# A change to a kernel

A Trainium2 kernel in raw Bass. Each change is traced through the code before it is run; then its result is given, and at the end why.

## The inputs

The reference program's inputs, by name, type and shape:

~~~text
L0_attn_hidden_states: float32 [8, 256, 256]
L0_attn_w_qa: float32 [192, 256]
L0_attn_q_a_ln_w: float32 [192]
L0_attn_w_qb: float32 [3072, 192]
L0_attn_w_kva: float32 [128, 256]
L0_attn_kv_a_ln_w: float32 [64]
L0_attn_w_kvb: float32 [4096, 64]
L0_attn_w_o: float32 [256, 2048]
L0_ffn_gate_w: float32 [8, 256]
L0_ffn_shared_wg: float32 [352, 256]
L0_ffn_shared_wu: float32 [352, 256]
L0_ffn_shared_wd: float32 [256, 352]
L0_ffn_exp_wg: float32 [8, 176, 256]
L0_ffn_exp_wu: float32 [8, 176, 256]
L0_ffn_exp_wd: float32 [8, 256, 176]
~~~

## The kernel

This version passes the check below. Parts that the changes do not touch are left out, as marked.

~~~python
from contextlib import ExitStack
import numpy as np
import concourse.bass as bass
from concourse import mybir
F32 = mybir.dt.float32
F32R = mybir.dt.float32r
I32 = mybir.dt.int32
U32 = mybir.dt.uint32
ALU = mybir.AluOpType
ACT = mybir.ActivationFunctionType
AX = mybir.AxisListType
P = 128
HID = 256
KH = HID // P
NSEQ, SEQ = 8, 256
TPS = SEQ // P
NT = NSEQ * TPS
NE, EFF, SFF = 8, 176, 352
TOPK, TOPK_SCALE = 2, 2.5
NH, QLR, KVL, DN, DR, DV = 16, 192, 64, 128, 64, 128
HG = 4
NHG = NH // HG
NUNIT = 3
SM_SCALE = float(DN + DR) ** -0.5
LN_EPS, RMS_EPS = 1e-5, 1e-6
QA = QLR + KVL + DR
REG = NT * P + P
NS = NT * TOPK + NE - 1
ROWS = NE * REG + (NE - 1) * P
ROW = HID + 2 * NE
# ... lines 31 to 39 stand in the diff
    SMALL[_n] = (NSMALL, _w)
    NSMALL += _w
# ... lines 42 to 48 left out
class Link:
    def __init__(self, eng, sem):
        self.eng, self.sem, self.n = eng, sem, 0
# ... lines 52 to 54 left out
    def __call__(self, ins):
        self.n += 1
        ins.then_inc(self.sem, 1)
        self.eng.wait_ge(self.sem, self.base + self.n)
def build(nc, d, out):
    with ExitStack() as ctx:
        def sb(name, shape, dt=F32, c=ctx):
            return c.enter_context(nc.sbuf_tensor(name, shape, dt))
        def sem(name):
            return ctx.enter_context(nc.semaphore(name))
        x = sb("x", [P, NT, HID])
        gs_h = sb("gs_h", [P, KH, NE + 2 * SFF], F32R)
        gs_l = sb("gs_l", [P, KH, NE + 2 * SFF], F32R)
# ... lines 68 to 75 left out
        before = sb("before", [P, P], F32R)
# ... lines 77 to 82 left out
        first_row, index, tiles_at, steps, token = (
# ... lines 84 to 105 left out
        xh = [sb(f"xh{i}", [P, KH, P], F32R) for i in range(2)]
        xl = [sb(f"xl{i}", [P, KH, P], F32R) for i in range(2)]
        fold = ExitStack()
        we_raw = sb("we_raw", [P, KH, NE, 2 * EFF], c=fold)
# ... lines 110 to 115 stand in the diff
        wvo_h = sb("wvo_h", [P, NH // 2, HID], F32R)
        wvo_l = sb("wvo_l", [P, NH // 2, HID], F32R)
        apart = ExitStack()
        xn2 = sb("xn2", [P, 2, HID], c=apart)
        qa = sb("qa", [P, 2, QA], c=apart)
# ... lines 121 to 129 left out
        nmax = sb("nmax", [P, NUNIT, HG], c=apart)
        rsum = sb("rsum", [P, NUNIT, HG], c=apart)
        rcp = sb("rcp", [P, NUNIT, HG], c=apart)
# ... lines 133 to 135 left out
        tl = [sb(f"tl{i}", [P, 3, 2, P], F32R, c=apart) for i in range(2)]
        rt2 = sb("rt2", [P, 2, HG, DR], c=apart)
# ... lines 138 to 143 stand in the diff
        web_2 = sb("web_2", [P, NE, HID], F32R)
        tile_bufs = ExitStack()
        xs = sb("xs", [P, NXS, ROW], c=tile_bufs)
        rxh = sb("rxh", [P, 2, KH, P], F32R, c=tile_bufs)
        rxl = sb("rxl", [P, 2, KH, P], F32R, c=tile_bufs)
# ... lines 149 to 163 left out
        late = ExitStack()
# ... lines 165 to 186 left out
        gs_raw = sb("gs_raw", [P, KH, NE + 2 * SFF], c=first_raws)
        wsd_raw = sb("wsd_raw", [P, 3, HID], c=first_raws)
        wqa_raw = sb("wqa_raw", [P, KH, QA], c=first_raws)
        first_raws.close()
        hid_b = sb("hid_b", [P, NT - 7, SFF])
        silu = sb("silu", [P, 2, SFF])
# ... lines 193 to 195 left out
        mv = sb("mv", [P, NT, 2])
        ve = sb("ve", [P, NT])
# ... lines 198 to 205 stand in the diff
        cnt = sb("cnt", [P, 6, NE])
        oh = sb("oh", [P, NT, TOPK, NE])
# ... lines 208 to 225 left out
        B = [ctx.enter_context(nc.psum_tensor(f"B{i}", [P, 512], F32)) for i in range(8)]
        xs_d = nc.dram_tensor("xs_d", [ROWS, ROW], F32, kind="Internal").ap()
        yt_d = nc.dram_tensor("yt_d", [YROWS, HID], F32, kind="Internal").ap()
# ... lines 229 to 234 stand in the diff
        sp_c = sem("sp_c")
        sp_c2 = sem("sp_c2")
        sp_sd = sem("sp_sd")
        sp_qa = sem("sp_qa")
        sp_wa = sem("sp_wa")
        sp_wb = sem("sp_wb")
        sp_we = {n: sem(f"sp_w{n}") for n in ("e00", "e01", "e10", "e11")}
        sp_keep = sem("sp_keep")
# ... lines 243 to 250 left out
        sp_yk = [sem(f"sp_yk{i}") for i in range(3)]
        sp_pad = sem("sp_pad")
# ... lines 253 to 259 stand in the diff
        v_zero = sem("v_zero")
        v_st = sem("v_st")
        g_pow = sem("g_pow")
        g_rs = sem("g_rs")
        a_xn = sem("a_xn")
# ... lines 265 to 273 stand in the diff
        v_gt = sem("v_gt")
# ... lines 275 to 338 left out
        a_t = sem("a_t")
        t_o = sem("t_o")
        a_o = sem("a_o")
# ... lines 342 to 357 stand in the diff
            if name in ("gate", "up"):
                c = GATE if name == "gate" else UP
                return gs_raw[:, :, c], gs_h[:, :, c], gs_l[:, :, c]
            if name == "qa":
                return wqa_raw[:, :, :], wqa_h[:, :, :], wqa_l[:, :, :]
            if name == "wa":
                return wea_raw[:, :, :], wea_h[:, :, :], wea_l[:, :, :]
            if name == "wb":
                return web_raw[:, :, :], web_1[:, :, :], web_2[:, :, :]
            k, half = int(name[1]), slice(4 * int(name[2]), 4 * int(name[2]) + 4)
# ... lines 368 to 373 stand in the diff
            i = (t - 2 * TPS) % 3
            return (yg_kv[:, i, :] if i < 2 else yg_first[:, :]), sp_yk[i]
        def split3(mm, out_, lh, ll, rh, rl, start, stop, **kw):
            mm(out_, lh, rh, start=start, stop=False, **kw)
            mm(out_, lh, rl, start=False, stop=False, **kw)
            return mm(out_, ll, rh, start=False, stop=stop, **kw)
# ... lines 380 to 382 left out
        def pairs(eng, first, last, body):
            body(first, first % 2, True, False)
            with eng.Fori(first + 1, last - 1, 2) as i:
                body(i, (first + 1) % 2, False, False)
                body(i + 1, first % 2, False, False)
            body(last, last % 2, False, True)
        @block.sync
        def _(sp):
            def load(t_, name, s_):
                sp.dma_start(t_[tuple(slice(None) for _ in t_.shape)], d[name]).then_inc(s_, 16)
# ... lines 393 to 424 stand in the diff
                hs = slice(4 * q, 4 * q + 4)
# ... lines 426 to 433 left out
            assert len(raw_parts) == NRAW
            def ffn(f):
# ... lines 436 to 442 stand in the diff
                for e in range(NE):
                    row = sp.value_load(pad_r[0:1, e:e + 1], min_val=0, max_val=NE * REG - P)
                    sp.dma_start(xs_d[bass.ds(row, P), :], d["padrows"]).then_inc(sp_pad, 16)
                sp.wait_ge(v_tab, f + 1)
                sp.wait_ge(sp_pad, 16 * NE * (f + 1))
                sp.wait_ge(g_sc, 16 * TOPK * NT * (f + 1))
                if f == 0:
                    sp.wait_ge(sp_tail, 16)
                for s in range(NS):
                    row = sp.value_load(tab_r[0:1, s:s + 1], min_val=0, max_val=ROWS - P)
                    if s >= NXS:
                        sp.wait_ge(t_rx, S0 + s - NXS + 1)
                        sp.wait_ge(v_ws, S0 + s - NXS + 1)
                    sp.dma_start(xs[:, s % NXS, :], xs_d[bass.ds(row, P), :]).then_inc(sp_xs[s % NXS], 16)
                    if f == 0 and 0 <= s - 8 < NRAW:
                        if s == 8:
# ... lines 459 to 464 stand in the diff
            ffn(0)
            sp.wait_ge(v_aw, 2)
            for t in range(NT):
                if t == 2 * TPS:
                    sp.wait_ge(t_w, 4)
                if t >= 2 * TPS + 3:
                    sp.wait_ge(v_c, t - 2)
                place, s_ = first_outputs(t)
                sp.dma_start(place, yt_v[:, t, :]).then_inc(s_, 16)
                if t in (1, 3):
                    half = t // 2
                    hs = slice(8 * half, 8 * half + 8)
                    sp.dma_start(wo_raw[:, hs, :], d["wo"][:, hs, :]).then_inc(sp_a2[half], 16)
            ffn(1)
            def load_output(t):
                sp.dma_start(yg[:, t % NYG, :], yt_v[:, t, :]).then_inc(sp_yg[t % NYG], 16)
            for t in range(NYG):
                load_output(t)
            for t in range(NT):
                if t % 2:
                    sp.wait_ge(g_c, t // 2 + 1)
                else:
                    sp.wait_ge(v_c, NT + t // 2 + 1)
                if t + NYG < NT:
                    load_output(t + NYG)
                sp.dma_start(out_v[:, t:t + 1, :], x[:, t:t + 1, :]).then_inc(sp_out, 16)
            sp.wait_ge(sp_out, 16 * NT)
        @block.tensor
        def _(pe):
            mm, tr = nc.tensor.matmul, nc.tensor.transpose
            def xt(f, t):
                T = f * NT + t
                pe.wait_ge(a_xn, T + 1)
                if T >= 2:
                    pe.wait_ge(v_xl, T - 1)
# ... lines 500 to 515 stand in the diff
                T0, S0, R0 = f * NT, f * NS, f * len(BATCHES)
                def rank(b):
                    a, z = BATCHES[b]
                    pe.wait_ge(v_mem, R0 + b + 1)
                    if f == 1 and b == 0:
                        pe.wait_ge(v_ux, NSEQ)
                    if b:
                        pe.wait_ge(v_slot, R0 + b)
                    mm(B[5][:, 0:NE * (z - a)], before[:, :], member[:, a:z, :].rearrange("p t e -> p (t e)"),
                       start=True, stop=False)
                    for t in range(z - 1):
                        c = max(a, t + 1)
                        last = mm(B[5][:, NE * (c - a):NE * (z - a)], ones[:, :],
                                  member[:, t, :].unsqueeze(1).broadcast_to([P, z - c, NE]), start=False, stop=t == z - 2)
                    last.then_inc(t_rank, 1)
                def count():
                    pe.wait_ge(v_mems, f + 1)
                    mm(B[6][:, 0:NE], ones[:, :].bitcast(F32), members[:, :], start=True, stop=True).then_inc(t_count, 1)
                HT = (4, 7)
                def ht(t):
                    pe.wait_ge(v_h, T0 + t + 1)
                    if t >= 2:
                        pe.wait_ge(v_hl, T0 + t - 1)
                    elif t == 0:
                        pe.wait_ge(v_zero, f + 1)
# ... lines 541 to 543 left out
                def down(t, after):
                    pe.wait_ge(v_hl, T0 + t + 1)
                    if f == 0 and t == 0:
                        low_done(pe, "sd")
                    if after:
                        pe.wait_ge(v_x, T0 + t - 1)
                    for i, (c, w) in enumerate(SHARED_CHUNKS):
# ... lines 551 to 568 stand in the diff
                    if t + 1 < n:
                        ht(t + 1)
# ... lines 571 to 579 stand in the diff
                    if s >= 2:
                        pe.wait_ge(v_rx, S0 + s - 1)
                    for k in range(KH):
# ... lines 583 to 586 left out
                def rup(s):
# ... lines 588 to 591 left out
                    elif s == 0:
                        pe.wait_ge(v_x, T0 + n)
# ... lines 594 to 607 left out
                def rdown(s):
# ... lines 609 to 621 left out
                    mm(y, hb, of(web_2, s), start=False, stop=True).then_inc(t_ry, 1)
# ... lines 623 to 655 left out
            def attention():
# ... lines 657 to 755 left out
                def sequence(b, par, first, last):
                    for gi in range(NHG):
# ... lines 758 to 792 left out
                        if first and gi == 0:
# ... lines 794 to 796 left out
                pairs(pe, 0, NSEQ - 1, sequence)
# ... lines 798 to 804 stand in the diff
            ffn(1)
        @block.scalar
# ... lines 807 to 823 stand in the diff
                        copy(wsd_h[0:w, 2, :], wsd_raw[0:w, 2, :]).then_inc(a_wh, 1)
                    else:
                        raw, hi, _ = weight(name)
                        copy(hi, raw).then_inc(a_wh, 1)
                def normalise(t):
                    act.wait_ge(g_rs, f * NT // 2 + t // 2 + 1)
                    fn(xn[:, t, 0:HID], x[:, t, :], ACT.Identity, bias=nmr[:, t:t + 1],
                       scale=rstd[:, t:t + 1]).then_inc(a_xn, 1)
                def gated(t):
# ... lines 833 to 875 stand in the diff
                        act.wait_ge(t_ru, S0 + s - 1)
                    copy(rxh[:, s % 2, :, :],
                         B[6 + s % 2][:, 0:HID].rearrange("p (k n) -> p k n", k=KH)).then_inc(a_rx, 1)
                def rgated(s):
# ... lines 880 to 882 left out
                    fn(rsilu[:, s % 2, :], B[s % 2][:, 0:EFF], ACT.Silu).then_inc(a_rs, 1)
                def high_rhidden(s):
# ... lines 885 to 887 left out
                    copy(rhh[:, s % 2, :], B[2 + s % 2][:, 0:2 * P]).then_inc(a_rt, 1)
                def weighted(s):
# ... lines 890 to 893 left out
                    fn(yb[:, s % NY, :], B[4 + s % 2][:, 0:HID], ACT.Copy, scale=sel[:, s % 4, 0:1]).then_inc(a_ry, 1)
# ... lines 895 to 897 left out
                for s in range(NS + 1):
# ... lines 899 to 906 left out
                    if f == 0 and s in (31, 33):
# ... lines 908 to 910 left out
                        fn(w[:, :, KVL:P], (rot1_raw, rot2_raw)[g][:, :, :], ACT.Copy,
                           scale=qs2[:, g:g + 1]).then_inc(a_w, 1)
# ... lines 913 to 915 left out
            def attention():
                def high_x(b):
                    for j in range(2):
                        act.wait_ge(t_ax, 2 * b + j + 1)
                        copy(xh[j][:, :, :], B[6 + j][:, 0:HID].rearrange("p (k n) -> p k n", k=KH)).then_inc(a_ax, 1)
                def copy_latents(b):
                    for j in range(2):
                        act.wait_ge(t_qa, 2 * b + j + 1)
                        copy(qa[:, j, :], B[6 + j][:, 0:QA]).then_inc(a_qa, 1)
# ... lines 925 to 956 left out
                def copy_probs(c, u):
                    act.wait_ge(t_t, 3 * c + u + 1)
                    bank = B[PROB_BANK[u]][:, :].rearrange("p (h n) -> p h n", h=HG)
# ... lines 960 to 969 left out
                def normalise_ahead(b):
                    act.wait_ge(g_rs, b + NT // 2 + 1)
                    for j in range(TPS):
                        fn(xn[:, TPS * b + j, 0:HID], x[:, TPS * b + j, :], ACT.Identity, bias=fnmr[:, j:j + 1],
                           scale=frstd[:, j:j + 1]).then_inc(a_xn, 1)
                def high_query_weights(c):
                    w = (wq1_h, wq2)[c][:, :].rearrange("p (h n) -> p h n", h=NH)
                    for i in range(2):
                        act.wait_ge(t_w, 2 * c + i + 1)
                        fn(w[:, 8 * i:8 * i + 8, 0:KVL], B[2 * c + i][:, :].rearrange("p (h n) -> p h n", h=8), ACT.Copy,
                           scale=qs2[:, c:c + 1]).then_inc(a_w, 1)
                def high_output_weights(q):
                    act.wait_ge(t_w, 5 + q)
                    fn(wvo_h[:, 2 * q:2 * q + 2, :], B[WVO_BANK[q]][:, :].rearrange("p (r n) -> p r n", r=2), ACT.Copy,
                       scale=kvln2[:, 0:1]).then_inc(a_w, 1)
# ... lines 985 to 1034 left out
        def _(dve):
# ... lines 1036 to 1038 left out
            def minus(out_, a, hi):
                return V.tensor_tensor(out_, a, hi.bitcast(F32), ALU.subtract)
            def low_part(w_l, w_h, src, scale, n):
                dve.wait_ge(a_w, n)
                V.scalar_tensor_tensor(w_l, src, scale, w_h.bitcast(F32), ALU.mult, ALU.subtract).then_inc(v_aw, 1)
            def low_query_weights(c, part):
                r = slice(0, P) if c == 0 else slice(64, P)
                hi = (wq1_h, wq2)[c][:, :].rearrange("p (h n) -> p h n", h=NH)[r]
                lo = (wq1_l, wq2)[c][:, :].rearrange("p (h n) -> p h n", h=NH)[r]
                if part == 2:
                    cs, hs, src, n = slice(KVL, P), slice(0, NH), (rot1_raw, rot2_raw)[c][r], c + 1
                else:
                    cs, hs, n = slice(0, KVL), slice(8 * part, 8 * part + 8), 2 * c + part + 3
# ... lines 1052 to 1063 stand in the diff
                    y = yg[:, t % NYG, :]
                    dve.wait_ge(sp_yg[t % NYG], 16 * (t // NYG + 1))
                else:
                    y, s_ = first_outputs(t)
                    dve.wait_ge(s_, 16 * (1 if t < 2 * TPS else (t - 2 * TPS) // 3 + 1))
# ... lines 1069 to 1071 left out
            def ffn(f):
                T0, S0, R0 = f * NT, f * NS, f * len(BATCHES)
# ... lines 1074 to 1089 left out
                def middle(t):
                    dve.wait_ge(t_u, T0 + t + 1)
                    dve.wait_ge(a_sl, T0 + t + 1)
                    V.tensor_tensor(hid(t), silu[:, t % 2, :], B[2 + t % 2][:, 0:SFF], ALU.mult).then_inc(v_h, 1)
                def low_weights(name):
                    high_done(dve, name)
                    if name == "sd":
                        w = SHARED_CHUNKS[2][1]
                        minus(wsd_l[:, 0:2, :], wsd_raw[:, 0:2, :], wsd_h[:, 0:2, :])
                        minus(wsd_l[0:w, 2, :], wsd_raw[0:w, 2, :], wsd_h[0:w, 2, :]).then_inc(v_wl, 1)
                    else:
                        raw, hi, lo = weight(name)
                        minus(lo, raw, hi).then_inc(v_wl, 1)
# ... lines 1103 to 1105 left out
                def sigmoid(b):
                    a, z, n = span(b)
                    dve.wait_ge(a_en, R0 + b + 1)
                    link(V.tensor_scalar(sg[:, a:z, :], en[:, a:z, :], 1.0, None, ALU.add))
                    link(V.reciprocal(sg[:, a:z, :], sg[:, a:z, :]))
                def compare(b):
                    a, z, n = span(b)
                    other = sg[:, a:z, :].unsqueeze(2).broadcast_to([P, n, NE, NE])
                    own = sg[:, a:z, :].unsqueeze(3).broadcast_to([P, n, NE, NE])
                    link(V.tensor_tensor(cge[:, 0:n, :, :], other, own, ALU.is_ge))
                    V.tensor_tensor(cgt[:, 0:n, :, :], other, own, ALU.is_gt).then_inc(v_gt, 1)
                def ties(b):
                    a, z, n = span(b)
                    ge = cge[:, 0:n, :, :]
                    link(V.tensor_tensor(ge, ge, tri8.unsqueeze(1).broadcast_to([P, n, NE, NE]), ALU.mult))
                    dve.wait_ge(v_gt, R0 + b + 1)
                    link(V.tensor_tensor(ge, ge, cgt[:, 0:n, :, :], ALU.max))
                def counted(b):
                    a, z, n = span(b)
                    link(V.tensor_reduce(cnt[:, 0:n, :], cge[:, 0:n, :, :], AX.X, ALU.add))
                    V.tensor_scalar(member[:, a:z, :], cnt[:, 0:n, :], float(TOPK), None, ALU.is_lt).then_inc(v_mem, 1)
                def chosen(b):
                    a, z, n = span(b)
                    c_, m_ = cnt[:, 0:n, :], sg[:, a:z, :]
                    link(V.scalar_tensor_tensor(m_, c_, float(TOPK), m_, ALU.is_lt, ALU.mult))
                    V.tensor_tensor(oh[:, a:z, :, :], c_.unsqueeze(2).broadcast_to([P, n, TOPK, NE]),
                                    pick.unsqueeze(1).broadcast_to([P, n, TOPK, NE]), ALU.is_equal)
                    link(V.tensor_reduce(den[:, 0, 0:n], m_, AX.X, ALU.add))
                def weights_of_picks(b):
                    a, z, n = span(b)
                    link(V.tensor_scalar(den[:, 1, 0:n], den[:, 0, 0:n], 1e-20, None, ALU.add))
                    V.tensor_tensor(xn[:, a:z, HID + NE:ROW], oh[:, a:z, 1, :],
                                    token[:, a:z].unsqueeze(2).broadcast_to([P, n, NE]), ALU.add)
                    link(V.reciprocal(den[:, 2, 0:n], den[:, 1, 0:n]))
                    link(V.scalar_tensor_tensor(xn[:, a:z, HID:HID + NE], sg[:, a:z, :], 0.5 * TOPK_SCALE,
                                                den[:, 2, 0:n].unsqueeze(2).broadcast_to([P, n, NE]), ALU.mult, ALU.mult))
                def positions(b):
                    a, z, n = span(b)
                    dve.wait_ge(t_rank, R0 + b + 1)
                    link(V.tensor_tensor(pos[:, 0:n, :], B[5][:, 0:NE * n].rearrange("p (t e) -> p t e", t=n),
                                         first_row.unsqueeze(1).broadcast_to([P, n, NE]), ALU.add))
                    link(V.tensor_tensor(ohp[:, 0:n, :, :], oh[:, a:z, :, :],
                                         pos[:, 0:n, :].unsqueeze(2).broadcast_to([P, n, TOPK, NE]), ALU.mult))
                def slots(b):
                    a, z, n = span(b)
                    link(V.tensor_reduce(slotf[:, 0:n, :], ohp[:, 0:n, :, :], AX.X, ALU.add))
                    V.tensor_copy(slot[:, a:z, :], slotf[:, 0:n, :]).then_inc(v_slot, 1)
                def all_members():
                    dve.wait_ge(v_mem, R0 + len(BATCHES))
                    V.tensor_reduce(members[:, :], member[:, :, :].bitcast(F32).rearrange("p t e -> p e t"), AX.X,
                                    ALU.add).then_inc(v_mems, 1)
# ... lines 1157 to 1181 left out
                def low_hidden(t):
                    dve.wait_ge(a_hh, T0 + t + 1)
                    if t >= 2:
                        dve.wait_ge(t_dn, T0 + t - 1)
                    minus(htl[:, t % 2, :, :], B[(4, 7)[t % 2]][:, 0:3 * P].rearrange("p (c n) -> p c n", c=3),
                          hth[:, t % 2, :, :]).then_inc(v_hl, 1)
                def add_down(t):
# ... lines 1189 to 1200 stand in the diff
                    V.tensor_scalar(before[:, :], mask[:, :], -1.0, None, ALU.is_lt)
                    V.tensor_scalar(ones[:, :], mask[:, :], 1.0, None, ALU.is_lt)
                for t in range(NT):
                    if t + 1 < NT:
                        low_xt(f, t + 1)
                    if f == 0 and t < 4:
# ... lines 1207 to 1270 stand in the diff
                        dve.wait_ge(t_ru, S0 + s - 1)
                    minus(rxl[:, s % 2, :, :], B[6 + s % 2][:, 0:HID].rearrange("p (k n) -> p k n", k=KH),
# ... lines 1273 to 1301 left out
                for s in range(NS + 1):
# ... lines 1303 to 1309 left out
                    if f == 0 and s == 30:
                        dve.wait_ge(sp_a1, NRAW * 16)
# ... lines 1312 to 1331 left out
            def attention():
# ... lines 1333 to 1357 left out
                def rotate_key(b):
                    dve.wait_ge(a_qa, 2 * b + 2)
                    half = DR // 2
# ... lines 1361 to 1381 left out
                def rotate_queries(c):
                    half = DR // 2
# ... lines 1384 to 1393 left out
                def low_queries(c):
                    dve.wait_ge(a_qt, 2 * c + 2)
                    minus(qtl[:, :, :], B[7][:, :].rearrange("p (h n) -> p h n", h=HG), qth[:, :, :]).then_inc(v_qt, 1)
                def maxima(c, u):
                    dve.wait_ge(t_s, 3 * c + u + 1)
                    nh = 4 if u == 0 else 2
                    s_ = B[u][:, :].rearrange("p (h n) -> p h n", h=nh)
                    diag = s_ if u == 0 else s_[:, :, P:SEQ]
                    link(V.tensor_tensor(diag, diag, mask[:, :].unsqueeze(1).broadcast_to([P, nh, P]), ALU.add))
                    V.tensor_reduce(nmax[:, u, 0:nh], s_, AX.X, ALU.max, negate=True).then_inc(v_m, 1)
# ... lines 1404 to 1427 left out
                def add_to_x(b):
                    dve.wait_ge(t_p, NHG * b + NHG)
# ... lines 1430 to 1433 left out
                low_query_weights(0, 1)
                combine(0, 0)
# ... lines 1436 to 1442 stand in the diff
                normalise(0)
# ... lines 1444 to 1508 left out
            dve.wait_ge(v_ux, NSEQ)
            ffn(1)
        @block.gpsimd
        def _(pool):
            G = nc.gpsimd
            def ffn(f):
                T0, S0, R0 = f * NT, f * NS, f * len(BATCHES)
                def rstd_of(i):
                    ts = slice(2 * i, 2 * i + 2)
                    pool.wait_ge(v_st, f * NT // 2 + i + 1)
# ... lines 1519 to 1528 stand in the diff
                    pool.wait_ge(a_xn, T0 + z)
                    for t in range(a, z):
                        for j in range(TOPK):
# ... lines 1532 to 1554 stand in the diff
                last.then_inc(g_pad, 1)
                for s in range(NS):
# ... lines 1557 to 1559 left out
                    G.tensor_copy(dest[:, s % 4:s % 4 + 1], sel[:, s % 4, 1:2]).then_inc(g_dest, 1)
# ... lines 1561 to 1575 left out
            def attention():
                def rstd_of(b):
                    pool.wait_ge(v_ast, b + 1)
                    G.tensor_tensor(arstd[:, :], ave[:, :], mhalf[:, 0:2], ALU.pow).then_inc(g_ars, 1)
                def rstd_ahead(b):
                    pool.wait_ge(v_st, b + NT // 2 + 1)
                    pool.wait_ge(a_xn, TPS * b + NT)
                    G.tensor_tensor(frstd[:, :], fve[:, :], mhalf[:, 0:2], ALU.pow).then_inc(g_pow, 1)
                    pool.wait_ge(g_pow, b + NT // 2 + 1)
                    G.tensor_tensor(fnmr[:, :], fnm[:, :], frstd[:, :], ALU.mult).then_inc(g_rs, 1)
# ... lines 1586 to 1589 left out
                def add_rotation(c):
                    for j in range(2):
                        pool.wait_ge(v_q, 2 * c + j + 1)
                        G.tensor_tensor(qsb[:, j, :, KVL:P], qsb[:, j, :, KVL:P], rt2[:, j, :, :], ALU.add).then_inc(g_q, 1)
# ... lines 1594 to 1622 left out
def kernel(**inputs):
# ... lines 1624 to 1633 left out
    web = np.zeros((P, NE, HID), np.float32)
# ... lines 1635 to 1677 left out
~~~

## The check

Each version is built for the chip and then run in the instruction-level simulator with its race detector on. The run must end, and the outputs must be finite and agree with the reference within bounds. A version can fail by a data race, a semaphore race, a deadlock, NaN or inf, wrong values, a read of memory that it has not written, or a refusal by the build. The simulator fills memory that was never written with NaN and refuses most reads of bytes that still belong to an earlier tile.

## Change 1, to the kernel above

~~~diff
--- before.py
+++ after.py
@@ -31,9 +31,10 @@
 SHARED_CHUNKS = [(0, P), (P, P), (2 * P, SFF - 2 * P)]
 EA, EB = P, EFF - P
 BATCHES = [(0, 5), (5, 11), (11, 16)]
-DOWNS_FIRST = [NT, 10]
+DOWNS_FIRST = [NT, 8]
 NXS, NY, NYG = 4, 3, 8
 NRAW = 14
+NKEEP = 16
 SMALL, NSMALL = {}, 0
 for _n, _w in (("tri8", NE * NE), ("upto8", NE * NE), ("pick", TOPK * NE), ("first_row", NE), ("index", NE),
                ("tiles_at", NT), ("steps", NS), ("token", NT)):
@@ -110,6 +111,10 @@
         wea_raw = sb("wea_raw", [P, NE, HID], c=fold)
         web_raw = sb("web_raw", [P, NE, HID], c=fold)
         fold.close()
+        turned = ExitStack()
+        xh_2 = sb("xh_2", [P, NT, KH, P], F32R, c=turned)
+        xl_2 = sb("xl_2", [P, NT, KH, P], F32R, c=turned)
+        turned.close()
         wq1_h = sb("wq1_h", [P, NH * P], F32R)
         wq1_l = sb("wq1_l", [P, NH * P], F32R)
         wq2 = sb("wq2", [P, NH * P], F32R)
@@ -138,6 +143,11 @@
         kt0 = [sb(f"kt0{i}", [P, P], c=apart) for i in range(2)]
         qt0 = sb("qt0", [P, HG, P], c=apart)
         apart.close()
+        turned = ExitStack()
+        xh_1 = sb("xh_1", [P, NT, KH, P], F32R, c=turned)
+        xl_1 = sb("xl_1", [P, NT, KH, P], F32R, c=turned)
+        turned.close()
+        xh_all, xl_all = (xh_1, xh_2), (xl_1, xl_2)
         wea_h = sb("wea_h", [P, NE, HID], F32R)
         wea_l = sb("wea_l", [P, NE, HID], F32R)
         web_1 = sb("web_1", [P, NE, HID], F32R)
@@ -198,8 +208,7 @@
         nm = sb("nm", [P, NT])
         rstd = sb("rstd", [P, NT])
         nmr = sb("nmr", [P, NT])
-        lg = sb("lg", [P, NT, NE])
-        en = lg
+        en = sb("en", [P, NT, NE])
         sg = sb("sg", [P, NT, NE])
         cgt = sb("cgt", [P, 6, NE, NE])
         cge = sb("cge", [P, 6, NE, NE])
@@ -229,6 +238,7 @@
         keep_d = nc.dram_tensor("keep_d", [P, 4, NE, HID], F32, kind="Internal").ap()
         sp_x0 = sem("sp_x0")
         sp_gs = sem("sp_gs")
+        sp_gu = sem("sp_gu")
         sp_x1 = sem("sp_x1")
         sp_x2 = sem("sp_x2")
         sp_id = sem("sp_id")
@@ -253,7 +263,6 @@
         sp_out = sem("sp_out")
         a_wh = sem("a_wh")
         v_wl = sem("v_wl")
-        g_wl = sem("g_wl")
         v_one = sem("v_one")
         v_link = sem("v_link")
         v_turn = sem("v_turn")
@@ -265,9 +274,9 @@
         t_xt = sem("t_xt")
         a_xh = sem("a_xh")
         v_xl = sem("v_xl")
+        t_l = sem("t_l")
         t_g = sem("t_g")
         t_u = sem("t_u")
-        a_lg = sem("a_lg")
         a_sl = sem("a_sl")
         v_h = sem("v_h")
         a_en = sem("a_en")
@@ -342,16 +351,11 @@
         v_o = sem("v_o")
         t_p = sem("t_p")
         v_ux = sem("v_ux")
-        HIGH = ["gate", "up", "e10", "e11", "wb", "sd", "e01", "qa", "e00", "wa"]
-        LOW_V = ["gate", "up", "sd", "qa", "e00", "wa"]
-        LOW_G = ["e10", "e11", "wb", "e01"]
+        HIGH = ["gate", "up", "sd", "e10", "qa", "e11", "e00", "e01", "wa", "wb"]
         def high_done(eng, name):
             eng.wait_ge(a_wh, HIGH.index(name) + 1)
         def low_done(eng, name):
-            if name in LOW_V:
-                eng.wait_ge(v_wl, LOW_V.index(name) + 1)
-            else:
-                eng.wait_ge(g_wl, LOW_G.index(name) + 1)
+            eng.wait_ge(v_wl, HIGH.index(name) + 1)
         GATE = slice(0, NE + SFF)
         UP = slice(NE + SFF, NE + 2 * SFF)
         def weight(name):
@@ -368,6 +372,10 @@
             return we_raw[:, k, half, :], we_h[:, k, half, :], we_l[:, k, half, :]
         PROB_BANK = (3, 4, 3)
         WVO_BANK = (4, 5, 3, 4)
+        LOGITS = B[3]
+        def routing_step(b):
+            z = BATCHES[b][1]
+            return z + 1 if z < NT else NT
         def first_outputs(t):
             if t < 2 * TPS:
                 return yg_rot[:, t, :], sp_yr[t]
@@ -393,32 +401,28 @@
             sp.dma_start(x[:, 0:2, :], x_v[:, 0:2, :]).then_inc(sp_x0, 16)
             load(ident, "ident", sp_id)
             gs = d["gs"].rearrange("(k p) n -> p k n", p=P)
-            for c in (GATE, UP):
-                sp.dma_start(gs_raw[:, :, c], gs[:, :, c]).then_inc(sp_gs, 16)
+            sp.dma_start(gs_raw[:, :, GATE], gs[:, :, GATE]).then_inc(sp_gs, 16)
             sp.dma_start(x[:, 2:6, :], x_v[:, 2:6, :]).then_inc(sp_x1, 16)
             sp.dma_start(x[:, 6:NT, :], x_v[:, 6:NT, :]).then_inc(sp_x2, 16)
             we = d["we"].rearrange("(k p) e n -> p k e n", p=P)
             def load_up(name):
                 k, half = int(name[1]), slice(4 * int(name[2]), 4 * int(name[2]) + 4)
                 sp.dma_start(we_raw[:, k, half, :], we[:, k, half, :]).then_inc(sp_we[name], 16)
-            load_up("e10")
-            load_up("e11")
             load(mask, "mask", sp_c)
             load(small, "small", sp_c)
-            load(web_raw, "web", sp_wb)
+            sp.dma_start(gs_raw[:, :, UP], gs[:, :, UP]).then_inc(sp_gu, 16)
             for i, (c, w) in enumerate(SHARED_CHUNKS):
                 sp.dma_start(wsd_raw[0:w, i, :], d["wsd"][c:c + w, :]).then_inc(sp_sd, 16)
+            load_up("e10")
+            sp.dma_start(wqa_raw[:, :, :], d["wqa"].rearrange("(k p) n -> p k n", p=P)).then_inc(sp_qa, 16)
+            load_up("e11")
+            load_up("e00")
             load_up("e01")
-            load_up("e00")
             load(wea_raw, "wea", sp_wa)
-            sp.dma_start(wqa_raw[:, :, :], d["wqa"].rearrange("(k p) n -> p k n", p=P)).then_inc(sp_qa, 16)
+            load(web_raw, "web", sp_wb)
             sp.dma_start(xs_d[NE * REG:ROWS, :], d["tailrows"]).then_inc(sp_tail, 16)
             for t_, s_ in ((cos, "cos"), (sin, "sin"), (kvln_row, "kvln_row"), (kvln2, "kvln2"), (qs, "qln")):
                 load(t_, s_, sp_c2)
-            low_done(sp, "wb")
-            low_done(sp, "wa")
-            for i, t_ in enumerate((wea_h, wea_l, web_1, web_2)):
-                sp.dma_start(keep_d[:, i, :, :], t_[:, :, :].bitcast(F32)).then_inc(sp_keep, 16)
             kv = d["kvbv"].rearrange("p (h e) n -> p h e n", e=2)
             raw_parts = []
             for q in range(4):
@@ -436,7 +440,7 @@
                 S0 = f * NS
                 if f == 1:
                     sp.wait_ge(v_ux, NSEQ)
-                    sp.wait_ge(sp_keep, 4 * 16)
+                    sp.wait_ge(sp_keep, NKEEP * 16)
                     for i, t_ in enumerate((wea_h, wea_l, web_1, web_2)):
                         sp.dma_start(t_[:, :, :].bitcast(F32), keep_d[:, i, :, :]).then_inc(sp_again, 16)
                 sp.wait_ge(v_pads, f + 1)
@@ -459,6 +463,14 @@
                             sp.wait_ge(v_x, NT)
                         dst, src = raw_parts[s - 8]
                         sp.dma_start(dst, src).then_inc(sp_a1, 16)
+                    if f == 0 and 0 <= s - 8 - NRAW < NKEEP:
+                        if s == 8 + NRAW:
+                            low_done(sp, "wb")
+                            low_done(sp, "wa")
+                        i, half = divmod(s - 8 - NRAW, 4)
+                        es = slice(2 * half, 2 * half + 2)
+                        t_ = (wea_h, wea_l, web_1, web_2)[i]
+                        sp.dma_start(keep_d[:, i, es, :], t_[:, es, :].bitcast(F32)).then_inc(sp_keep, 16)
                 for i in range(NY):
                     sp.wait_ge(g_ys[i], 16 * y_count(f, i))
             yt_v = yt_d[0:TOPK * NT * P, :].rearrange("(t p j) d -> p t (j d)", p=P, j=TOPK)
@@ -500,16 +512,27 @@
                 for k in range(KH):
                     last = tr(B[6 + t % 2][:, k * P:(k + 1) * P], xn[:, t, k * P:(k + 1) * P], ident[:, :])
                 last.then_inc(t_xt, 1)
+            def gate(f, t):
+                pe.wait_ge(v_xl, f * NT + t + 1)
+                if t == 0 and f == 0:
+                    low_done(pe, "gate")
+                if t == 0 and f == 1:
+                    pe.wait_ge(a_t, NUNIT * NHG * NSEQ)
+                for k in range(KH):
+                    last = split3(mm, LOGITS[:, t * NE:(t + 1) * NE], xh_all[f][:, t, k, :], xl_all[f][:, t, k, :],
+                                  gs_h[:, k, 0:NE], gs_l[:, k, 0:NE], k == 0, k == KH - 1)
+                last.then_inc(t_l, 1)
             def up(f, t):
                 T = f * NT + t
-                pe.wait_ge(v_xl, T + 1)
+                if t == 1:
+                    pe.wait_ge(a_en, (f + 1) * len(BATCHES))
                 if t >= 2:
                     pe.wait_ge(v_h, T - 1)
-                for name, c, bank, s_ in (("gate", GATE, B[t % 2], t_g), ("up", UP, B[2 + t % 2], t_u)):
-                    if T == 0:
-                        low_done(pe, name)
+                if T == 0:
+                    low_done(pe, "up")
+                for c, bank, s_ in ((slice(NE, NE + SFF), B[t % 2], t_g), (UP, B[2 + t % 2], t_u)):
                     for k in range(KH):
-                        last = split3(mm, bank[:, 0:c.stop - c.start], xh[t % 2][:, k, :], xl[t % 2][:, k, :],
+                        last = split3(mm, bank[:, 0:SFF], xh_all[f][:, t, k, :], xl_all[f][:, t, k, :],
                                       gs_h[:, k, c], gs_l[:, k, c], k == 0, k == KH - 1)
                     last.then_inc(s_, 1)
             def ffn(f):
@@ -551,18 +574,24 @@
                         last = split3(mm, B[2 + t % 2][:, 0:HID], hth[0:w, t % 2, i, :], htl[0:w, t % 2, i, :],
                                       wsd_h[0:w, i, :], wsd_l[0:w, i, :], i == 0, i == len(SHARED_CHUNKS) - 1)
                     last.then_inc(t_dn, 1)
+                def ranks(i):
+                    for b in range(len(BATCHES)):
+                        if i == routing_step(b) + 2:
+                            rank(b)
                 if f == 0:
                     pe.wait_ge(sp_id, 16)
                     xt(f, 0)
                 for t in range(NT):
-                    if t + 1 < NT:
-                        xt(f, t + 1)
-                    for b, (a, z) in enumerate(BATCHES):
-                        if t == z + 3:
-                            rank(b)
                     if not (f == 1 and t == 0):
-                        up(f, t)
-                last_b = len(BATCHES) - 1
+                        if t + 1 < NT:
+                            xt(f, t + 1)
+                        gate(f, t)
+                    ranks(t)
+                for t in range(NT):
+                    up(f, t)
+                    ranks(NT + t)
+                    if t == 3:
+                        count()
                 n = DOWNS_FIRST[f]
                 ht(0)
                 for t in range(n):
@@ -571,9 +600,6 @@
                     if t == 0:
                         pe.wait_ge(v_h, T0 + NT)
                     down(t, t >= 2)
-                    if t == 2:
-                        rank(last_b)
-                        count()
                 expert = {}
                 def rx(s):
                     pe.wait_ge(sp_xs[s % NXS], 16 * xs_count(f, s))
@@ -798,7 +824,8 @@
                 c = NHG * NSEQ - 1
                 xt(1, 0)
                 head_outputs(c, NHG - 1, (NSEQ - 1) % 2)
-                up(1, 0)
+                xt(1, 1)
+                gate(1, 0)
                 out_projection(c, NHG - 1, NSEQ - 1)
             ffn(0)
             attention()
@@ -807,17 +834,16 @@
         def _(act):
             copy, fn = nc.scalar.copy, nc.scalar.activation
             def high_xt(f, t):
-                T = f * NT + t
-                act.wait_ge(t_xt, T + 1)
-                if T >= 2:
-                    act.wait_ge(t_u, T - 1)
-                copy(xh[t % 2][:, :, :], B[6 + t % 2][:, 0:HID].rearrange("p (k n) -> p k n", k=KH)).then_inc(a_xh, 1)
+                act.wait_ge(t_xt, f * NT + t + 1)
+                copy(xh_all[f][:, t, :, :], B[6 + t % 2][:, 0:HID].rearrange("p (k n) -> p k n", k=KH)).then_inc(a_xh, 1)
             def ffn(f):
                 T0, S0, R0 = f * NT, f * NS, f * len(BATCHES)
                 def high_weights(name):
-                    ready = {"gate": (sp_gs, 32), "up": (sp_gs, 32), "sd": (sp_sd, 48), "qa": (sp_qa, 16),
+                    ready = {"gate": (sp_gs, 16), "up": (sp_gu, 16), "sd": (sp_sd, 48), "qa": (sp_qa, 16),
                              "wa": (sp_wa, 16), "wb": (sp_wb, 16)}
                     act.wait_ge(*(ready[name] if name in ready else (sp_we[name], 16)))
+                    if name == "wa":
+                        act.wait_ge(t_u, NT)
                     if name == "sd":
                         w = SHARED_CHUNKS[2][1]
                         copy(wsd_h[:, 0:2, :], wsd_raw[:, 0:2, :])
@@ -833,43 +859,45 @@
                     act.wait_ge(t_g, T0 + t + 1)
                     if t >= 2:
                         act.wait_ge(v_h, T0 + t - 1)
-                    copy(lg[:, t, :], B[t % 2][:, 0:NE]).then_inc(a_lg, 1)
-                    fn(silu[:, t % 2, :], B[t % 2][:, NE:NE + SFF], ACT.Silu).then_inc(a_sl, 1)
+                    fn(silu[:, t % 2, :], B[t % 2][:, 0:SFF], ACT.Silu).then_inc(a_sl, 1)
                 def exponentials_of_gates(b):
                     a, z = BATCHES[b]
-                    nc.scalar.preload_act_table(ACT.Exp)
-                    act.wait_ge(a_lg, T0 + z)
-                    fn(en[:, a:z, :], lg[:, a:z, :], ACT.Exp, scale=-1.0).then_inc(a_en, 1)
-                    nc.scalar.preload_act_table(ACT.Silu)
+                    act.wait_ge(t_l, T0 + z)
+                    fn(en[:, a:z, :], LOGITS[:, NE * a:NE * z].rearrange("p (t e) -> p t e", e=NE), ACT.Exp,
+                       scale=-1.0).then_inc(a_en, 1)
                 def high_hidden(t):
                     act.wait_ge(t_ht, T0 + t + 1)
                     if t >= 2:
                         act.wait_ge(t_dn, T0 + t - 1)
                     copy(hth[:, t % 2, :, :],
                          B[(4, 7)[t % 2]][:, 0:3 * P].rearrange("p (c n) -> p c n", c=3)).then_inc(a_hh, 1)
-                nc.scalar.preload_act_table(ACT.Silu)
                 if f == 0:
+                    nc.scalar.preload_act_table(ACT.Exp)
                     normalise(0)
                     normalise(1)
                     high_xt(f, 0)
                     high_weights("gate")
-                    high_weights("up")
                     normalise(2)
-                late_weights = HIGH[2:] if f == 0 else []
                 for t in range(NT):
                     if t + 1 < NT:
                         high_xt(f, t + 1)
-                    gated(t)
                     if t + 3 < NT and (f == 0 or t + 3 >= NT - TPS):
                         normalise(t + 3)
+                    if f == 0 and t == 6:
+                        high_weights("up")
                     for b, (a, z) in enumerate(BATCHES):
-                        if t == z - 1:
+                        if t == min(z, NT - 1):
                             exponentials_of_gates(b)
-                    if late_weights and t >= 1:
-                        high_weights(late_weights.pop(0))
+                nc.scalar.preload_act_table(ACT.Silu)
+                for t in range(NT):
+                    gated(t)
+                    if f == 0 and t % 2 and t // 2 < 6:
+                        high_weights(HIGH[2 + t // 2])
                 n = DOWNS_FIRST[f]
                 for t in range(n):
                     high_hidden(t)
+                    if f == 0 and t in (2, 5):
+                        high_weights("wa" if t == 2 else "wb")
                 def high_rx(s):
                     act.wait_ge(t_rx, S0 + s + 1)
                     if s >= 2:
@@ -1052,12 +1080,9 @@
                     src = B[2 * c + part][r, :].rearrange("p (h n) -> p h n", h=8)
                 low_part(lo[:, hs, cs], hi[:, hs, cs], src, qs2[r, c:c + 1], n)
             def low_xt(f, t):
-                T = f * NT + t
-                dve.wait_ge(a_xh, T + 1)
-                if T >= 2:
-                    dve.wait_ge(t_u, T - 1)
-                minus(xl[t % 2][:, :, :], B[6 + t % 2][:, 0:HID].rearrange("p (k n) -> p k n", k=KH),
-                      xh[t % 2][:, :, :]).then_inc(v_xl, 1)
+                dve.wait_ge(a_xh, f * NT + t + 1)
+                minus(xl_all[f][:, t, :, :], B[6 + t % 2][:, 0:HID].rearrange("p (k n) -> p k n", k=KH),
+                      xh_all[f][:, t, :, :]).then_inc(v_xl, 1)
             def combine(f, t):
                 dve.wait_ge(v_x, f * NT + t + 1)
                 if f:
@@ -1189,12 +1214,19 @@
                     dve.wait_ge(t_dn, T0 + t + 1)
                     V.scalar_tensor_tensor(x[:, t, :], B[2 + t % 2][:, 0:HID], 0.5, x[:, t, :], ALU.mult,
                                            ALU.add).then_inc(v_x, 1)
+                def routing(i, late):
+                    first, second = (sigmoid, ties, chosen, positions), (compare, counted, weights_of_picks, slots)
+                    for b in range(len(BATCHES)):
+                        p = i - routing_step(b)
+                        if 0 <= p < 4:
+                            (second if late else first)[p](b)
+                            if late and p == 1 and b == len(BATCHES) - 1:
+                                all_members()
                 if f == 0:
                     variances_of(0)
                     variances_of(1)
                     low_xt(f, 0)
                     low_weights("gate")
-                    low_weights("up")
                     variances_of(2)
                     variances_of(3)
                     dve.wait_ge(sp_c, 2 * 16)
@@ -1207,64 +1239,38 @@
                         variances_of(4 + t)
                     if f == 1 and t == 0:
                         variances_of(7)
-                    for b, (a, z) in enumerate(BATCHES):
-                        if t == z:
-                            sigmoid(b)
-                        if t == z + 1:
-                            ties(b)
-                        if t == z + 2:
-                            chosen(b)
-                        if t == z + 3:
-                            positions(b)
-                    middle(t)
-                    for b, (a, z) in enumerate(BATCHES):
-                        if t == z:
-                            compare(b)
-                        if t == z + 1:
-                            counted(b)
-                        if t == z + 2:
-                            weights_of_picks(b)
-                        if t == z + 3:
-                            slots(b)
-                    if f == 0 and t in (4, 9, 10, 15):
-                        low_weights({4: "sd", 9: "qa", 10: "e00", 15: "wa"}[t])
-                last_b = len(BATCHES) - 1
-                for i in (4, 7):
-                    last = V.memset(B[i][96:P, 2 * P:3 * P], 0.0)
-                last.then_inc(v_zero, 1)
-                n = DOWNS_FIRST[f]
-                low_hidden(0)
-                for t in range(n):
-                    if t + 1 < n:
-                        low_hidden(t + 1)
-                    if t == 0:
-                        sigmoid(last_b)
-                    if t == 1:
-                        ties(last_b)
-                    if t == 2:
-                        chosen(last_b)
-                    if t == 3:
-                        positions(last_b)
+                    if f == 0 and t == 11:
+                        low_weights("up")
+                    routing(t, False)
+                    routing(t, True)
+                for t in range(NT):
+                    routing(NT + t, False)
                     if t == 4:
                         tiles_of_experts()
                     if t == 5:
                         experts_passed()
                     if t == 6:
                         table_of_rows()
-                    add_down(t)
-                    if t == 0:
-                        compare(last_b)
-                    if t == 1:
-                        counted(last_b)
-                        all_members()
-                    if t == 2:
-                        weights_of_picks(last_b)
-                    if t == 3:
-                        slots(last_b)
+                    middle(t)
+                    routing(NT + t, True)
                     if t == 4:
                         tiles_before()
                     if t == 5:
                         table_of_experts()
+                    if t == 7:
+                        for i in (4, 7):
+                            last = V.memset(B[i][96:P, 2 * P:3 * P], 0.0)
+                        last.then_inc(v_zero, 1)
+                    if f == 0 and t in (8, 9, 10, 12):
+                        low_weights({8: "sd", 9: "e10", 10: "qa", 12: "e11"}[t])
+                n = DOWNS_FIRST[f]
+                low_hidden(0)
+                for t in range(n):
+                    if t + 1 < n:
+                        low_hidden(t + 1)
+                    add_down(t)
+                    if f == 0 and t in (1, 3, 5, 8):
+                        low_weights({1: "e00", 3: "e01", 5: "wa", 8: "wb"}[t])
                 def low_rx(s):
                     dve.wait_ge(a_rx, S0 + s + 1)
                     if s >= 2:
@@ -1436,7 +1442,7 @@
                 low_query_weights(1, 0)
                 low_query_weights(1, 1)
                 combine(0, 1)
-                dve.wait_ge(sp_keep, 4 * 16)
+                dve.wait_ge(sp_keep, NKEEP * 16)
                 dve.wait_ge(v_c, TPS)
                 variances(0)
                 low_output_weights(0)
@@ -1519,10 +1525,6 @@
                     G.tensor_tensor(rstd[:, ts], ve[:, ts], mhalf[:, 0:2], ALU.pow).then_inc(g_pow, 1)
                     pool.wait_ge(g_pow, f * NT // 2 + i + 1)
                     G.tensor_tensor(nmr[:, ts], nm[:, ts], rstd[:, ts], ALU.mult).then_inc(g_rs, 1)
-                def low_weights(name):
-                    high_done(pool, name)
-                    raw, hi, lo = weight(name)
-                    G.tensor_tensor(lo, raw, hi.bitcast(F32), ALU.subtract).then_inc(g_wl, 1)
                 def scatter(b):
                     a, z = BATCHES[b]
                     pool.wait_ge(v_slot, R0 + b + 1)
@@ -1532,23 +1534,10 @@
                             G.indirect_dma_start(out=xs_d[:, :],
                                                  out_offset=bass.IndirectOffsetOnAxis(slot[:, t, j:j + 1], 0),
                                                  in_=xn[:, t, :], in_offset=None).then_inc(g_sc, 16)
-                if f == 0:
-                    for i in range(4):
-                        rstd_of(i)
-                    low_weights("e10")
-                    rstd_of(4)
-                    rstd_of(5)
-                    low_weights("e11")
-                    rstd_of(6)
-                    rstd_of(7)
-                    low_weights("wb")
-                    scatter(0)
-                    low_weights("e01")
-                else:
-                    rstd_of(7)
-                    scatter(0)
-                scatter(1)
-                scatter(2)
+                for i in range(8) if f == 0 else (7,):
+                    rstd_of(i)
+                for b in range(len(BATCHES)):
+                    scatter(b)
                 pool.wait_ge(g_sc, 16 * TOPK * NT * (f + 1))
                 for c in (P, P + 64):
                     last = G.memset(rhid[:, :, c + EB:c + 64], 0.0)
~~~

### Trace

1. The hunks in order.
   - Constants: `DOWNS_FIRST` becomes [16, 8], and `NKEEP = 16` is new.
   - SBUF: `xh_2/xl_2` lie over `wq1_h` onward, and `xh_1/xl_1` over `wea_h` onward. `lg` goes and `en` becomes its own tensor.
   - Semaphores: `sp_gu` and `t_l` are new; `g_wl` and `a_lg` go.
   - `HIGH` is one order for both halves. `LOGITS = B[3]` and `routing_step` are new.
   - SP: loads are reordered, and the keep copies become 16 pieces inside the tile loop.
   - PE: `gate` is separated from `up`. All transposes and gates come first, then the ups. Ranks and count move, and `xt(1, 1)` and `gate(1, 0)` come before the last `out_projection`.
   - ACT: `high_xt` writes `xh_all`, the exponentials read `LOGITS` directly, and weight copies move.
   - DVE: `low_xt`, `routing`, the memset and the low weights move. The keep wait uses NKEEP.
   - Pool: its low weights go, and the order is rstd, then scatters.

2. Space and aliasing for f=0. `xh_1` is 16·2·128·4 = 16384 B and `xl_1` the same, 32768 B together. `wea_h, wea_l, web_1, web_2` are 8192 B each, also 32768 B, so the two sets coincide. Can a weight copy overwrite turned activations still in use? "wa" has `act.wait_ge(t_u, NT)`, "wb" follows on ACT, and the DVE low parts wait for `a_wh`. All 16 ups have finished reading by then. Closed. `lg` and the new `en` are both 512 B, so there is no growth.

3. Aliasing for f=1. `wq1_h`, `wq1_l`, `wq2` and `wvo_h` are 8192 B each, so `xh_2` covers the first two and `xl_2` the last two. Tile 0 touches `wq1_h` and `wq2`. Is `wvo_h` overwritten while `out_projection` reads it? That takes `xl_2[:, 8..15]`, written by `low_xt` inside DVE `ffn(1)`, after `dve.wait_ge(v_ux, NSEQ)`. Closed. The positions of query readers are left out. The lines deciding whether B[3], B[6] and B[7] are otherwise used by `head_outputs` and `out_projection` are left out too. `gate(1, 0)` waits `a_t` = 3·4·8 = 96, which covers the probability reads of B[3].

4. Raw weights. `gs_raw` is 5696 B, `wsd_raw` 3072 B and `wqa_raw` 2560 B; `hid_b` (9·1408 = 12672 B) lies over them. The body of `hid` is left out; if `hid_b` holds tiles 7 to 15, tile 7 is the first to reach `gs_raw`, tile 11 `wsd_raw` and tile 13 `wqa_raw`. DVE finishes "up" at t=11 of the first loop, "sd" at t=8 of the second and "qa" at t=10. All come earlier on that queue, each `minus` waits for ACT's copy, and `middle(t)` waits for the `t_u` of `up(t)`, which waited for the `v_h` of `middle(t-2)`, so those reads are complete before tiles 7, 11 and 13 are written. Closed under that mapping.

5. Weight order. ACT copies gate, up (t=6), then at odd t = 1, 3, 5, 7, 9, 11 sd, e10, qa, e11, e00, e01, then wa and wb in the downs. DVE does gate, up, sd(8), e10(9), qa(10), e11(12), then e00(1), e01(3), wa(5), wb(8). Both match `HIGH`, so `v_wl` counts name the right parts. Gate needs only the 16 of `sp_gs` and up the 16 of `sp_gu`. Closed.

6. Keep copies. NS = 32 + 7 = 39. Pieces run at s = 22 to 37, exactly 16, with `i, half = divmod(..., 4)` covering four tensors by four pairs of experts. Both waits use 16·16 = 256. Closed.

7. Deadlock over routing. `routing_step` gives 6, 12, 16.
   - Batch 0: sigmoid at DVE i=6 needs `a_en` 1, which ACT issues at t=5 after `t_l` 5. `counted` is at i=7, PE rank at i=8, and `positions` at i=9 needs only rank(0), issued after `gate(8)`.
   - Batch 1: counted i=13, rank i=14, positions i=15.
   - Batch 2: ACT t=15 waits `t_l` 16; counted is at i=17, i.e. second-loop t=1. Rank follows `up(2)`, which needs only `v_h` 1. `positions(2)` is at t=3, before `middle(3)`, and is met.
   - `count` follows `up(3)` and needs `v_mems` from t=1. `tiles_of_experts` at t=4 comes after it.
   No cycle appears. `count` writes B[6] after `gate(15)` waited for all of `v_xl`, so the turn banks are free.

8. Memset of B[4] and B[7] at DVE t=7. Are transposes of B[7] finished? DVE has itself completed `low_xt(15)`, which waited for `a_xh`, and `ht(0)` waits `v_zero`. Closed.

9. B[3] between gates and ups. `up(1)` is the first up to write B[3], and it waits `a_en` at (f+1)·3. `up(0)` uses B[0] and B[2]. Closed for the ups. Accumulation: each gate group of six matmuls closes before the next one starts. A later start clears bits of the bank but leaves earlier data, so the values hold.

10. B[3] between gates and exponentials. All 16 tiles' logits sit in one bank, 8 columns each (512 B of 2048). What orders `gate(5)` against ACT's read of tiles 0..4?
    - ACT at t=5 issues `high_xt(f, 6)`, then `exponentials_of_gates(0)`, which waits `t_l` ≥ 5, meaning `gate(4)` is done. It reads `LOGITS[:, 0:40]`.
    - PE at t=5 issues `xt(6)`, then `gate(5)`, which waits only `v_xl` ≥ 6. That follows `a_xh` 6, produced by `high_xt(5)` at ACT t=4, before the exponential.
    - `gate(6)` needs `a_xh` 7, from `high_xt(6)`, also issued before the exponential.
    So `gate(5)` and `gate(6)` can write columns 40..55 of B[3] on all four quadrants while ACT reads columns 0..39 there. No PE wait on `a_en` exists until `up(1)`.

11. Is disjointness of columns enough? The Trainium skill's PSUM page states that TensorE writing and ScalarE reading one bank × quadrant together raises `PSUM_COLLISION`, disjoint columns included, and that guarding must be by bank × quadrant. The bytes do not overlap, so a detector comparing bytes only would stay silent; the check's data-race class includes bank conflicts.

12. The other batches. Batch 1 at ACT t=11 reads columns 40..87 after `t_l` 11, while `gate(11)` and `gate(12)` are unordered with it. Batch 2 reads after all 16 gates and is clean. The printed old code copied logits from B[t%2], with `up(t+2)` held by `v_h`, which follows ACT's reads through `a_sl`; that bank separation is gone here.

13. Weighing. Overlays, counts, weight order and routing close as far as the printed lines reach. The unclosed place is B[3], where ACT's exponentials of batches 0 and 1 have nothing ordering them against later gates. That conflict is met first, in f=0 near tile 5. The remaining doubt is whether the detector works by bank or by byte. The forecast is a data race of the PSUM bank kind.

Verdict before the run: it fails with a data race (chance of passing: 38 in 100).

### Result

The version failed with a data race.

~~~text
PsumBankConflict: PSUM bank conflict (core 0): Activation READ(B3) and the earlier PE WRITE(B3) both use PSUM bank 3, partitions 0-31, and nothing orders them: the earlier instruction is PE instruction #50 and engine Activation is only synchronized with PE instructions through #44.
Prior Instruction I-1735 :  PE Matmult out=[dt.float32@B3_set+40:[[512, 128], [1, 8]]] in=[dt.float32r@gs_h_set+712:[[1424, 128], [1, 8]], dt.float32r@xl_1_set+1408:[[4096, 128], [1, 128]]] start_tensor_calc=False stop_tensor_calc=True tile_size=(128, 128) tile_position=(0, 0)  update:S[t_l]++1
Current Instruction I-9422 : ACT Activation wait:S[t_l]>=5 out=[dt.float32@en_set:[[128, 128], [1, 40]]] in=[dt.float32@B3_set:[[512, 128], [1, 40]], 0, -1, 0] func=ActivationFunctionType.Exp  update:S[a_en]++1
~~~

## Trying a fix

Steps 10 and 12 found it: the prior line, PE #50, is tile 5's last gate product (B3 offset 40, xl_1 offset 1408), while the current Activation reads columns 0 to 39 after t_l >= 5, synchronized only through #44. Separate batch banks B[0], B[1], B[3] mend batches 0 and 1.

~~~diff
--- before.py
+++ after.py
@@ -373,5 +373,6 @@
         PROB_BANK = (3, 4, 3)
         WVO_BANK = (4, 5, 3, 4)
-        LOGITS = B[3]
+        def logits(t):
+            return (B[0], B[1], B[3])[[t < z for _, z in BATCHES].index(True)]
         def routing_step(b):
             z = BATCHES[b][1]
@@ -520,5 +521,5 @@
                     pe.wait_ge(a_t, NUNIT * NHG * NSEQ)
                 for k in range(KH):
-                    last = split3(mm, LOGITS[:, t * NE:(t + 1) * NE], xh_all[f][:, t, k, :], xl_all[f][:, t, k, :],
+                    last = split3(mm, logits(t)[:, t * NE:(t + 1) * NE], xh_all[f][:, t, k, :], xl_all[f][:, t, k, :],
                                   gs_h[:, k, 0:NE], gs_l[:, k, 0:NE], k == 0, k == KH - 1)
                 last.then_inc(t_l, 1)
@@ -864,5 +865,5 @@
                     a, z = BATCHES[b]
                     act.wait_ge(t_l, T0 + z)
-                    fn(en[:, a:z, :], LOGITS[:, NE * a:NE * z].rearrange("p (t e) -> p t e", e=NE), ACT.Exp,
+                    fn(en[:, a:z, :], logits(a)[:, NE * a:NE * z].rearrange("p (t e) -> p t e", e=NE), ACT.Exp,
                        scale=-1.0).then_inc(a_en, 1)
                 def high_hidden(t):
~~~

Each t_l wait now covers every gate write to its bank. up(0) reuses B[0] after gate(15), whose v_xl wait follows high_xt(15) and thus batch 0's read; up(1) waits a_en before B[1] and B[3]. gate(1, 0) takes B[0], which the old up(1, 0) used there. No count or space total changes. The left-out attention banks and the early xt(1, 1) into B[7] remain the main risk. Chance of passing: 72 in 100.

The patched version passed the check.

The run confirms that batch banks B[0], B[1] and B[3] clear the conflict and that no second fault showed; the patched version was not run on a chip. The patch cures the fault: no wait is added, and early gates and transposes still run ahead of the exponentials. It gives up only the single logits bank. The forecast left open which banks the left-out attention lines use. The pass settles that for this check, and the printed lines show no other place to mend.

## Why change 1 failed

The deciding rule, in the message and on the Trainium skill's PSUM page, is bank × quadrant, not bytes. Before the change the exponentials read `lg`, an SBUF copy, so they touched no PSUM bank at all.

A chip would be harmed when the accesses overlap: that page measures a TensorE write against a ScalarE read as `PSUM_COLLISION` with mostly wrong reads. This kernel on a chip: not run.

The trace in hindsight. The forecast was right. Step 10 decided it by finding that `gate(5)` waits only for `v_xl` ≥ 6, and step 11 supplied the bank rule. The result settles step 13's doubt, "whether the detector works by bank or by byte": it works by bank and partitions, since columns 40 to 47 and 0 to 39 do not overlap. Step 12's second conflict, batch 1 against `gate(11)` and `gate(12)`, is absent from the patched version, where those gates write B[3] and the read is of B[1]. Step 4 rested on the left-out body of `hid`; step 3 left the readers of the query weights and the banks of `head_outputs` and `out_projection` open.

To carry over. When per-tile matmul results are gathered in the same partition quadrants of one PSUM bank and read by another engine in batches while later tiles are still being written, check that something orders the next tile's matmul with each batch's read. Disjoint columns do not help; separate banks per batch do, provided each read comes after its bank's last write and the bank's next writer is ordered after the read, directly or through other waits.
